# A change to a kernel

A Trainium2 kernel in raw Bass. Each change is traced through the code before it is run; then its result is given, and at the end why.

## The inputs

The reference program's inputs, by name, type and shape:

~~~text
L0_attn_X: float32 [4, 512, 512]
L0_attn_ln_w: float32 [512]
L0_attn_ln_b: float32 [512]
L0_attn_W_in: float32 [512, 1536]
L0_attn_W_out: float32 [512, 512]
L0_ffn_gate_w: float32 [512, 64]
L0_ffn_bias: float32 [64]
L0_ffn_w_gate: float32 [64, 512, 192]
L0_ffn_w_up: float32 [64, 512, 192]
L0_ffn_w_down: float32 [64, 192, 512]
L0_ffn_ws_gate: float32 [512, 192]
L0_ffn_ws_up: float32 [512, 192]
L0_ffn_ws_down: float32 [192, 512]
~~~

## The kernel

This version passes the check below. Parts that the changes do not touch are left out, as marked.

~~~python
from contextlib import ExitStack
import concourse.bass as bass
import numpy as np
from concourse import mybir
F32 = mybir.dt.float32
F32R = mybir.dt.float32r
BF16 = mybir.dt.bfloat16
U32 = mybir.dt.uint32
ALU = mybir.AluOpType
ACT = mybir.ActivationFunctionType
AX = mybir.AxisListType.X
D = 512
T = 2048
NT = 16
B = 4
S = 512
NH = 16
DH = 32
E = 64
K = 6
F = 192
FH = 96
CAP = 96
NG = 8
KG = 4
ROW = D + E
EPS = 1e-5
BIG = 3.0e38
SM = float(1.0 / np.sqrt(np.float32(DH)))
C_ID, C_UT, C_LM, C_IE, C_RB, C_TK, C_N = 0, 128, 256, 320, 384, 448, 464
# ... lines 31 to 47 left out
class Queues:
    def __init__(self, nc, ctx):
        self.items = {n: [] for n in ("pe", "act", "dve", "pool", "sp")}
        self.sem = {n: ctx.enter_context(nc.semaphore("done_" + n)) for n in self.items}
# ... lines 52 to 54 left out
    def op(self, eng, fn, *waits):
        self.count[eng] += 1
        self.items[eng].append((fn, waits, self.sem[eng], 1))
        return ("done_" + eng, self.sem[eng], self.count[eng])
    def quiet(self, eng, fn, *waits):
        self.items[eng].append((fn, waits, None, 0))
    def dma(self, eng, name, sem, fn, *waits):
        self.dma_count[name] = self.dma_count.get(name, 0) + 16
        self.items[eng].append((fn, waits, sem, 16))
        self.dma_last[name] = (name, sem, self.dma_count[name])
        return self.dma_last[name]
    def wait(self, eng, *waits):
        self.items[eng].append((None, waits, None, 0))
    def all_done(self):
        return [("done_" + n, self.sem[n], v) for n, v in self.count.items() if v] + list(self.dma_last.values())
    def emit(self, eng, e):
        seen = {}
        for fn, waits, sem, by in self.items[eng]:
            for w in waits:
                for name, s, v in (w if isinstance(w, list) else [w]):
                    if seen.get(name, 0) < v:
                        e.wait_ge(s, v)
                        seen[name] = v
            if fn is not None:
                ins = fn(e)
                if sem is not None:
                    ins.then_inc(sem, by)
def macaron_kernel(nc, X_in, ln_w, ln_b, W_in, W_out, gate_w, bias, w_gate, w_up, w_down,
                   ws_gate, ws_up, ws_down, consts, rope, out):
    x_rows = X_in.rearrange("b s d -> (b s) d")
    o_rows = out.rearrange("b s d -> (b s) d")
    with ExitStack() as ctx:
        base = 16 * 1024 + 128
        names = {}
        def at(name, off, shape, dt=F32):
            names[name] = names.get(name, 0) + 1
            return nc.alloc_sbuf_tensor_at(f"{name}_{names[name]}", shape, dt, offset=base + off)
        def sem(name):
            return ctx.enter_context(nc.semaphore(name))
        KB = 1024
        X = at("X", 0, [128, NT, D])
        cst = at("cst", 32 * KB, [128, C_N])
        utb = at("utb", 34 * KB, [128, 128], BF16)
        onb = at("onb", 34 * KB + 256, [128, 128], BF16)
        biasb = at("biasb", 34 * KB + 512, [128, E])
        lnw = at("lnw", 34 * KB + 768, [128, 4])
        lnb = at("lnb", 34 * KB + 800, [128, 4])
        gw = at("gw", 35 * KB, [128, 4, E])
        wsgu = at("wsgu", 36 * KB, [128, 4, 2, F])
        wsd = at("wsd", 42 * KB, [128, 2, D])
        A0 = 46 * KB
        ident = cst[:, C_ID:C_ID + 128]
        ps = [ctx.enter_context(nc.psum_tensor(f"ps{i}", [128, 2, 512], F32)) for i in range(4)]
        def bank(i):
            return ps[i // 2][:, i % 2, :]
        q = Queues(nc, ctx)
        op, dma = q.op, q.dma
        s_x = [sem(f"s_x{g}") for g in range(4)]
        s_c = sem("s_c")
# ... lines 114 to 128 stand in the diff
        tcb = op("dve", lambda e: e.memset(onb[:, :], 1.0))
        t_x = [tx[i // 4] for i in range(NT)]
        def rstd(src_var, ve, sq, r, t, wait):
            a = op("dve", lambda e: e.tensor_scalar(ve, src_var, EPS, None, ALU.add), wait)
            b = op("act", lambda e: e.activation(sq, ve, ACT.Sqrt), a)
            c = op("dve", lambda e: e.reciprocal(r, sq), b)
            c = op("dve", lambda e: e.tensor_tensor(t, r, r, ALU.mult), c)
            c = op("dve", lambda e: e.tensor_tensor(t, t, ve, ALU.mult), c)
# ... lines 137 to 150 stand in the diff
            osb = [at("osb", o + 6144 + j * 2048, [CAP, D]) for j in range(3)]
            A2 = A1 + 40 * KB
            R = [at(f"R{j}", A2 + 4 * KB * j, [128, NT, E]) for j in range(7)]
            keyT = at("keyT", A2 + 32 * KB, [128, T // 2])
            sgs = at("sgs", A2 + 36 * KB, [FH, 2, S])
            hTs = at("hTs", A2 + 40 * KB, [FH, 2, S])
            A3 = A2 + 44 * KB
            BS = at("BS", A3, [128, NT, 6])
            MV = at("MV", A3 + 384, [128, NT, 2])
            VE = at("VE", A3 + 512, [128, NT])
            SQ = at("SQ", A3 + 576, [128, NT])
            RS = at("RS", A3 + 640, [128, NT])
            TM = at("TM", A3 + 704, [128, NT])
            V8 = at("V8", A3 + 768, [128, NT, 8])
            I8 = at("I8", A3 + 1280, [128, NT, 8], U32)
            i6 = at("i6", A3 + 2304, [128, NT])
            den = at("den", A3 + 2368, [128, NT])
            lst = at("lst", A3 + 2432, [128, CAP])
            cand = at("cand", A3 + 2816, [E, 2 * CAP])
            first = at("first", A3 + 3584, [E, CAP])
            tok = at("tok", A3 + 3968, [CAP, E], U32)
            tokf = at("tokf", A3 + 4224, [CAP, E])
            assert A3 + 4480 <= 207 * KB
            xn_d = nc.dram_tensor(f"xn_d{n}", [T, ROW], F32, kind="Internal").ap()
# ... lines 175 to 181 stand in the diff
                gu, wd = ring[x % NR]
                nm, s = f"ring{n}_{x % NR}", s_ring[x % NR]
# ... lines 184 to 189 stand in the diff
                tiles = range(4 * g, 4 * g + 4)
                for i in tiles:
                    tb[i] = op("dve", lambda e, i=i: e.bn_stats(BS[:, i, :], X[:, i, :]), t_x[i])
                for i in tiles:
                    tb[i] = op("dve", lambda e, i=i: e.bn_aggr(MV[:, i, :], BS[:, i, :]), tb[i])
                gs = slice(4 * g, 4 * g + 4)
                tr = rstd(MV[:, gs, 1], VE[:, gs], SQ[:, gs], RS[:, gs], TM[:, gs], tb[4 * g + 3])
                for i in tiles:
                    w = [t_evT[i - 4], t_xnd[i - 4]] if i >= 4 else []
                    tn = op("dve", lambda e, i=i: e.tensor_scalar(XN[:, i % 4, :], X[:, i, :], MV[:, i, 0:1], RS[:, i:i + 1],
                                                                  ALU.subtract, ALU.mult), tr, *w)
                    t_xnd[i] = dma("act", f"xn{n}_{i % 4}", s_xn[i % 4], lambda e, i=i: e.dma_start(
                        xn_d[128 * i:128 * i + 128, 0:D], XN[:, i % 4, :]), tn)
                    w = [t_evT[i - 2]] if i >= 2 else []
                    for c in range(4):
                        tt = op("pe", lambda e, i=i, c=c: e.transpose(bank(i % 2)[:, 128 * c:128 * c + 128], XN[:, i % 4, c:D:4], ident),
                                tn, tc, *w)
                    t_evT[i] = op("act", lambda e, i=i: e.copy(xnT[:, :, 128 * i:128 * i + 128],
                                                               bank(i % 2).rearrange("p (c t) -> p c t", c=4)), tt)
# ... lines 209 to 215 stand in the diff
                for j in range(4):
                    for c in range(4):
                        t_up[gq] = op("pe", lambda e, j=j, c=c: e.matmul(
                            bank(4 + j)[0:FH, :], wsgu[:, c, j // 2, FH * (j % 2):FH * (j % 2) + FH],
                            xnT[:, c, S * gq:S * gq + S], start=(c == 0), stop=(c == 3)), tfw, t_evT[4 * gq + 3], *w)
            def shared_act(gq):
                w = [t_hs[gq - 1]] if gq else []
                a = op("act", lambda e: e.activation(sgs[:, :, :], ps[2][0:FH, :, :], ACT.Silu), t_up[gq], *w)
                w = [t_dn[gq - 1]] if gq else []
                t_hs[gq] = op("dve", lambda e: e.tensor_tensor(hTs[:, :, :], sgs[:, :, :], ps[3][0:FH, :, :], ALU.mult), a, *w)
            def shared_down(gq):
                for j in range(4):
                    i = 4 * gq + j
                    w = [t_shc[i - 2]] if i >= 2 else [t_evT[NT - 1]]
                    for h in range(2):
                        t_dn[gq] = op("pe", lambda e, j=j, i=i, h=h: e.matmul(
                            bank(i % 2), hTs[:, h, 128 * j:128 * j + 128], wsd[0:FH, h, :],
                            start=(h == 0), stop=(h == 1)), t_hs[gq], *w)
                    w = [t_sh[i - 4]] if i >= 4 else [t_xnd[NT - 4 + i]]
                    t_shc[i] = op("act", lambda e, i=i: e.activation(XN[:, i % 4, :], bank(i % 2), ACT.Copy, scale=0.5), t_dn[gq], *w)
                    t_sh[i] = op("pool", lambda e, i=i: e.tensor_tensor(X[:, i, :], X[:, i, :], XN[:, i % 4, :], ALU.add), t_shc[i])
                    w_out.append(dma("act", f"y{n}", s_y, lambda e, i=i: e.dma_start(y[128 * i:128 * i + 128, :], X[:, i, :]), t_sh[i]))
# ... lines 238 to 240 left out
            bE = lambda ap: ap.unsqueeze(2).to_broadcast([128, NT, E])
            cE = lambda o: cst[:, o:o + 64].unsqueeze(1).to_broadcast([128, NT, E])
            dv = lambda fn, *w: op("dve", fn, *w)
            TT = lambda o, a, b, f: (lambda e: e.tensor_tensor(o, a, b, f))
            shared_up(0)
            t_sc = op("act", lambda e: e.activation(SC.rearrange("p (a i) e -> p a (i e)", a=2), ps[1][:, :, :], ACT.Sigmoid), t_lg[NT - 1])
# ... lines 247 to 249 left out
            t = dv(TT(SB, SC, biasb[:, :].unsqueeze(1).to_broadcast([128, NT, E]), ALU.add), t_sc, tc)
# ... lines 251 to 265 left out
            t = dv(TT(gsum, h3, l3, ALU.add), t)
            G3 = gsum.rearrange("p (i g) -> p i g", g=NG)
            ga = G3.unsqueeze(2).to_broadcast([128, NT, NG, NG])
            gb = G3.unsqueeze(3).to_broadcast([128, NT, NG, NG])
# ... lines 270 to 272 left out
            t = dv(TT(P2, P2, cE(C_LM), ALU.mult), t)
            t = dv(TT(P1, P1, P2, ALU.add), t)
            t = dv(lambda e: e.tensor_reduce(rank, grp(P1), AX, ALU.add), t)
            t = dv(lambda e: e.tensor_scalar(msk, rank, float(KG), None, ALU.is_lt), t)
            t = dv(lambda e: e.tensor_scalar(neg, msk, BIG, -BIG, ALU.mult, ALU.add), t)
            bg = lambda ap: ap.unsqueeze(2).to_broadcast([128, 128, 8])
            t = dv(TT(grp(P1), s8, bg(msk), ALU.mult), t)
            t = dv(TT(grp(P1), grp(P1), bg(neg), ALU.add), t)
            shared_act(1)
            for i in range(NT):
                tv = dv(lambda e, i=i: e.max(V8[:, i, :], P1[:, i, :]), t)
            for i in range(NT):
                ti = dv(lambda e, i=i: e.max_index(I8[:, i, :], V8[:, i, :], P1[:, i, :]), tv)
# ... lines 286 to 288 left out
            t3 = dv(TT(P3, P1, bE(V8[:, :, K - 1]), ALU.is_gt), t)
            t = dv(TT(P2, P2, SEL, ALU.mult), t)
            t_sel = dv(TT(SEL, P2, P3, ALU.add), t, t3)
            t_key = dv(lambda e: e.scalar_tensor_tensor(
                out=P1, in0=SEL, scalar=float(T), in1=cst[:, C_TK:C_TK + 16].unsqueeze(2).to_broadcast([128, NT, E]),
                op0=ALU.mult, op1=ALU.add), t_sel)
            for i in range(8):
                tp = op("pe", lambda e, i=i: e.transpose(bank(2 + i // 4)[:, 128 * (i % 4):128 * (i % 4) + 128],
                                                         flat(P1)[:, 128 * i:128 * i + 128], ident), t_key, t_sc)
            shared_up(2)
            shared_down(1)
            t = dv(TT(P2, SC, SEL, ALU.mult), t_sel)
            t = dv(lambda e: e.tensor_reduce(den[:, :], P2, AX, ALU.add), t)
            t = dv(lambda e: e.reciprocal(den[:, :], den[:, :]), t)
            t = dv(lambda e: e.scalar_tensor_tensor(out=W, in0=P2, scalar=1.25, in1=bE(den[:, :]), op0=ALU.mult, op1=ALU.mult), t)
            t_wd = dma("act", f"w{n}", s_w, lambda e: e.dma_start(xn_d[:, D:ROW].rearrange("(i p) e -> p i e", p=128), W), t)
            t_kT = dv(lambda e: e.tensor_copy(keyT[:, :].rearrange("p (a b) -> p a b", a=2), ps[1][:, :, :]), tp)
            shared_act(2)
            t = t_kT
            for r in range(CAP // 8):
                t = dv(lambda e, r=r: e.max(lst[:, 8 * r:8 * r + 8], keyT[:, :]), t)
                if r < CAP // 8 - 1:
# ... lines 311 to 314 left out
                    shared_act(3)
            dv(lambda e: e.tensor_copy(cand[:, 0:CAP], lst[0:E, :]), t)
            t = dv(lambda e: e.tensor_copy(cand[:, CAP:2 * CAP], lst[E:128, :]), t)
            for r in range(CAP // 8):
                t = dv(lambda e, r=r: e.max(first[:, 8 * r:8 * r + 8], cand[:, :]), t)
                if r < CAP // 8 - 1:
                    t = dv(lambda e, r=r: e.match_replace(cand[:, :], first[:, 8 * r:8 * r + 8], cand[:, :], 0.0), t)
            tp = op("pe", lambda e: e.transpose(bank(2)[0:CAP, 0:E], first[:, :], cst[0:E, C_ID:C_ID + E]), t, t_kT)
            t = dv(lambda e: e.tensor_scalar(tokf[:, :], bank(2)[0:CAP, 0:E], float(T), float(T), ALU.is_gt, ALU.mult), tp)
            t_tok = dv(lambda e: e.scalar_tensor_tensor(out=tok[:, :], in0=tokf[:, :], scalar=float(T), in1=bank(2)[0:CAP, 0:E],
                                                        op0=ALU.add, op1=ALU.subtract), t)
# ... lines 326 to 336 stand in the diff
                if x < E:
# ... lines 338 to 344 stand in the diff
                if 0 <= x < E:
                    gu, wd = ring[x % NR]
                    w = [t_h[x - 2]] if x >= 2 else []
                    for j in range(4):
                        for c in range(4):
                            t_gu[x] = op("pe", lambda e, x=x, gu=gu, j=j, c=c: e.matmul(
                                bank(2 + x % 2)[0:FH, CAP * j:CAP * j + CAP], gu[:, c, j // 2, FH * (j % 2):FH * (j % 2) + FH],
                                bufT[x % 2][:, c, :], start=(c == 0), stop=(c == 3)), t_bT[x], t_ring[x], *w)
                    w = [t_h[x - 2]] if x >= 2 else []
                    a = op("act", lambda e, x=x: e.activation(sg[x % 2][:, :, :].rearrange("p a b -> p (a b)"),
                                                              bank(2 + x % 2)[0:FH, 0:2 * CAP], ACT.Silu), t_gu[x], *w)
                    w = [t_d[x - 2]] if x >= 2 else []
                    t_h[x] = op("dve", lambda e, x=x: e.tensor_tensor(
                        hT[x % 2][:, :, :].rearrange("p a b -> p (a b)"), sg[x % 2][:, :, :].rearrange("p a b -> p (a b)"),
                        bank(2 + x % 2)[0:FH, 2 * CAP:4 * CAP], ALU.mult), a, *w)
                x = st - 2
                if 0 <= x < E:
                    gu, wd = ring[x % NR]
                    w = [t_ev[x - 2]] if x >= 2 else [t_hs[3]]
                    for h in range(2):
                        t_d[x] = op("pe", lambda e, x=x, wd=wd, h=h: e.matmul(bank(4 + x % 2)[0:CAP, :], hT[x % 2][:, h, :], wd[:, h, :],
# ... lines 366 to 590 stand in the diff
        block = ctx.enter_context(nc.Block())
        block.sync(lambda e: q.emit("sp", e))
        block.scalar(lambda e: q.emit("act", e))
        block.vector(lambda e: q.emit("dve", e))
        block.gpsimd(lambda e: q.emit("pool", e))
        block.tensor(lambda e: q.emit("pe", e))
_INS = ["L0_attn_X", "L0_attn_ln_w", "L0_attn_ln_b", "L0_attn_W_in", "L0_attn_W_out", "L0_ffn_gate_w", "L0_ffn_bias",
        "L0_ffn_w_gate", "L0_ffn_w_up", "L0_ffn_w_down", "L0_ffn_ws_gate", "L0_ffn_ws_up", "L0_ffn_ws_down"]
def kernel(**inputs):
    import concourse.bacc as bacc
    from concourse.bass_utils import run_bass_kernel_spmd
    nc = bacc.Bacc("TRN2", target_bir_lowering=False, num_devices=1)
    given = {n: np.ascontiguousarray(inputs[n]) for n in _INS}
    given["consts"], given["rope"] = shape_constants()
    arrays, args = {}, []
    for n, a in given.items():
        arrays["in_" + n] = a
        args.append(nc.dram_tensor("in_" + n, a.shape, mybir.dt.from_np(a.dtype), kind="ExternalInput").ap())
    args.append(nc.dram_tensor("out_0", (B, S, D), F32, kind="ExternalOutput").ap())
# ... lines 610 to 612 left out
~~~

## The check

Each version is built for the chip and then run in the instruction-level simulator with its race detector on. The run must end, and the outputs must be finite and agree with the reference within bounds. A version can fail by a data race, a semaphore race, a deadlock, NaN or inf, wrong values, a read of memory that it has not written, or a refusal by the build. The simulator fills memory that was never written with NaN and refuses most reads of bytes that still belong to an earlier tile. The race detector takes semaphore waits and drains, with what follows from them, as order. Queue order serves between TensorE's matmuls and transposes, except in the row-tile case below; on another engine it does not order a compute instruction's write after an earlier compute instruction's read, whatever the distance. It also counts as data races, when nothing orders them, two engines on one PSUM bank and 32-partition quadrant, reads included; two matmuls from different row tiles of one tiling mode into one bank and quadrant; and two Pool instructions in which different Q7 cores both read or both write the same 16 partitions, the cores being counted from each operand's start partition. A wait on an engine's compute instruction covers its earlier compute instructions. Most reads of SBUF or PSUM bytes last written under another tensor's name are refused, padding included.

## Change 1, to the kernel above

~~~diff
--- before.py
+++ after.py
@@ -114,15 +114,15 @@
         s_ln = sem("s_ln")
         s_fw = sem("s_fw")
         s_aw = sem("s_aw")
+        AW = 156 * KB
+        win = at("win", AW, [128, 4, 3 * D])
+        wout = at("wout", AW + 24 * KB, [128, 4, D])
+        rp = at("rp", AW + 32 * KB, [128, 2, S])
         tx = [dma("sp", f"x{g}", s_x[g], lambda e, g=g: e.dma_start(
             X[:, 4 * g:4 * g + 4, :], x_rows[512 * g:512 * g + 512, :].rearrange("(i p) d -> p i d", p=128)))
             for g in range(4)]
         tc = dma("act", "c", s_c, lambda e: e.dma_start(cst[:, :], consts))
         tc = dma("act", "c", s_c, lambda e: e.dma_start(biasb[:, :], bias.partition_broadcast(128)))
-        tc = dma("act", "c", s_c, lambda e: e.dma_start(gw[:, :, :], gate_w.rearrange("(p c) n -> p c n", c=4)))
-        tfw = dma("act", "fw", s_fw, lambda e: e.dma_start(wsgu[:, :, 0, :], ws_gate.rearrange("(p c) n -> p c n", c=4)))
-        tfw = dma("act", "fw", s_fw, lambda e: e.dma_start(wsgu[:, :, 1, :], ws_up.rearrange("(p c) n -> p c n", c=4)))
-        tfw = dma("act", "fw", s_fw, lambda e: e.dma_start(wsd[0:FH, :, :], ws_down.rearrange("(c p) n -> p c n", c=2)))
         tln = dma("act", "ln", s_ln, lambda e: e.dma_start(lnw[:, :], ln_w.rearrange("(p c) -> p c", c=4)))
         tln = dma("act", "ln", s_ln, lambda e: e.dma_start(lnb[:, :], ln_b.rearrange("(p c) -> p c", c=4)))
         op("dve", lambda e: e.tensor_copy(utb[:, :], cst[:, C_UT:C_UT + 128]), tc)
@@ -137,14 +137,14 @@
             c = op("dve", lambda e: e.tensor_scalar(t, t, -0.5, 1.5, ALU.mult, ALU.add), c)
             return op("dve", lambda e: e.tensor_tensor(r, r, t, ALU.mult), c)
         def ffn(n, t_x, y):
-            NR = 7
+            NR, NB = 7, 6
             ring = [(at("gu", A0 + r * 10 * KB, [128, 4, 2, F]), at("wd", A0 + r * 10 * KB + 6 * KB, [FH, 2, D]))
                     for r in range(NR)]
             A1 = A0 + 70 * KB
             xnT = at("xnT", A1, [128, 4, T])
             XN = at("XN", A1 + 32 * KB, [128, 4, D])
-            buf = [at("buf", A1 + j * 2304, [CAP, ROW]) for j in range(4)]
-            o = A1 + 4 * 2304
+            buf = [at("buf", A1 + j * 2304, [CAP, ROW]) for j in range(NB)]
+            o = A1 + NB * 2304
             bufT = [at("bufT", o + j * 1536, [128, 4, CAP]) for j in range(2)]
             sg = [at("sg", o + 3072 + j * 768, [FH, 2, CAP]) for j in range(2)]
             hT = [at("hT", o + 4608 + j * 768, [FH, 2, CAP]) for j in range(2)]
@@ -175,7 +175,7 @@
             s_ring = [sem(f"s_ring{n}_{r}") for r in range(NR)]
             s_xn = [sem(f"s_xn{n}_{r}") for r in range(4)]
             s_w = sem(f"s_w{n}")
-            s_buf = [sem(f"s_buf{n}_{r}") for r in range(4)]
+            s_buf = [sem(f"s_buf{n}_{r}") for r in range(NB)]
             s_out = sem(f"s_out{n}")
             s_y = sem(f"s_y{n}")
             def load(x, *waits):
@@ -184,6 +184,10 @@
                 dma("sp", nm, s, lambda e: e.dma_start(gu[:, :, 0, :], w_gate[x].rearrange("(p c) f -> p c f", c=4)), *waits)
                 dma("sp", nm, s, lambda e: e.dma_start(gu[:, :, 1, :], w_up[x].rearrange("(p c) f -> p c f", c=4)))
                 return dma("sp", nm, s, lambda e: e.dma_start(wd[:, :, :], w_down[x].rearrange("(c p) h -> p c h", c=2)))
+            tfw = dma("act", "fw", s_fw, lambda e: e.dma_start(gw[:, :, :], gate_w.rearrange("(p c) n -> p c n", c=4)))
+            tfw = dma("act", "fw", s_fw, lambda e: e.dma_start(wsgu[:, :, 0, :], ws_gate.rearrange("(p c) n -> p c n", c=4)))
+            tfw = dma("act", "fw", s_fw, lambda e: e.dma_start(wsgu[:, :, 1, :], ws_up.rearrange("(p c) n -> p c n", c=4)))
+            tfw = dma("act", "fw", s_fw, lambda e: e.dma_start(wsd[0:FH, :, :], ws_down.rearrange("(c p) n -> p c n", c=2)))
             t_ring = {x: load(x) for x in range(NR)}
             tb, t_evT, t_lg, t_xnd = {}, {}, {}, {}
             for g in range(4):
@@ -209,7 +213,7 @@
                     for c in range(4):
                         t_lg[i] = op("pe", lambda e, i=i, c=c: e.matmul(
                             bank(2 + i // 8)[:, 64 * (i % 8):64 * (i % 8) + 64],
-                            xnT[:, c, 128 * i:128 * i + 128], gw[:, c, :], start=(c == 0), stop=(c == 3)), t_evT[i])
+                            xnT[:, c, 128 * i:128 * i + 128], gw[:, c, :], start=(c == 0), stop=(c == 3)), t_evT[i], tfw)
             t_hs, t_up, t_sh, t_dn, t_shc, w_out = {}, {}, {}, {}, {}, []
             def shared_up(gq):
                 w = [t_hs[gq - 1]] if gq else []
@@ -326,11 +330,11 @@
             shared_down(3)
             t_buf, t_bT, t_gu, t_h, t_d, t_ev, t_out = {}, {}, {}, {}, {}, {}, {}
             def gather(x):
-                w = [t_ev[x - 4]] if x >= 4 else [t_tok, t_wd, t_up[3]] + [t_xnd[i] for i in range(NT - 4, NT)]
-                t_buf[x] = dma("pool", f"buf{n}_{x % 4}", s_buf[x % 4], lambda e: e.indirect_dma_start(
-                    out=buf[x % 4][:, :], out_offset=None, in_=xn_d, in_offset=bass.IndirectOffsetOnAxis(ap=tok[:, x:x + 1], axis=0),
+                w = [t_ev[x - NB]] if x >= NB else [t_tok, t_wd, t_up[3]] + [t_xnd[i] for i in range(NT - 4, NT)]
+                t_buf[x] = dma("pool", f"buf{n}_{x % 4}", s_buf[x % NB], lambda e: e.indirect_dma_start(
+                    out=buf[x % NB][:, :], out_offset=None, in_=xn_d, in_offset=bass.IndirectOffsetOnAxis(ap=tok[:, x:x + 1], axis=0),
                     bounds_check=T - 1, oob_is_err=True), *w)
-            for x in range(4):
+            for x in range(NB):
                 gather(x)
             for st in range(E + 2):
                 x = st
@@ -338,7 +342,7 @@
                     w = [t_bT[x - 2]] if x >= 2 else [t_shc[NT - 1]]
                     for c in range(4):
                         tt = op("pe", lambda e, x=x, c=c: e.transpose(bank(x % 2)[:, CAP * c:CAP * c + CAP],
-                                                                      buf[x % 4][:, c:D:4], cst[0:CAP, C_ID:C_ID + CAP]), t_buf[x], *w)
+                                                                      buf[x % NB][:, c:D:4], cst[0:CAP, C_ID:C_ID + CAP]), t_buf[x], *w)
                     w = [t_gu[x - 2]] if x >= 2 else []
                     t_bT[x] = op("act", lambda e, x=x: e.copy(bufT[x % 2][:, :, :], bank(x % 2)[:, 0:4 * CAP].rearrange("p (c t) -> p c t", c=4)), tt, *w)
                 x = st - 1
@@ -366,225 +370,206 @@
                                                                             start=(h == 0), stop=(h == 1)), t_h[x], *w)
                     w = [t_out[x - 3]] if x >= 3 else []
                     t_ev[x] = op("dve", lambda e, x=x: e.tensor_scalar(osb[x % 3][:, :], bank(4 + x % 2)[0:CAP, :],
-                                                                       buf[x % 4][:, D + x:D + x + 1], None, ALU.mult), t_d[x], *w)
+                                                                       buf[x % NB][:, D + x:D + x + 1], None, ALU.mult), t_d[x], *w)
+                    if x + NB < E:
+                        gather(x + NB)
                     t_out[x] = dma("pool", f"out{n}", s_out, lambda e, x=x: e.indirect_dma_start(
                         out=y, out_offset=bass.IndirectOffsetOnAxis(ap=tok[:, x:x + 1], axis=0), in_=osb[x % 3][:, :], in_offset=None,
                         bounds_check=T - 1, oob_is_err=True, compute_op=ALU.add), t_ev[x], *(w_out[-1:] if x == 0 else [t_out[x - 1]]))
                     if x + NR < E:
                         t_ring[x + NR] = load(x + NR, t_d[x])
-                    if x + 4 < E:
-                        gather(x + 4)
             return t_out[E - 1]
         def phase():
             done = q.all_done()
             for n in q.items:
                 q.wait(n, done)
-        def attention(t_x):
-            win = at("win", A0, [128, 4, 3 * D])
-            wout = at("wout", A0 + 24 * KB, [128, 4, D])
-            rp = at("rp", A0 + 32 * KB, [128, 2, S])
-            xT = at("xT", A0 + 36 * KB, [128, 4, S])
-            Z = at("Z", A0 + 44 * KB, [128, 2, D])
-            ZH = at("ZH", A0 + 48 * KB, [128, 2, D])
-            V = at("V", A0 + 52 * KB, [128, 4, NH, 64])
-            HI = at("HI", A0 + 68 * KB, [128, 4, S], F32R)
-            LO = at("LO", A0 + 76 * KB, [128, 4, S], F32R)
-            Qs = at("Qs", A0 + 84 * KB, [98, 8, S], F32R)
-            Ks = at("Ks", A0 + 100 * KB, [98, 8, S], F32R)
-            PT = [at("PT", A0 + 116 * KB + 4 * KB * j, [128, 2, S]) for j in range(4)]
-            cT = at("cT", A0 + 132 * KB, [128, 4, S])
-            t1 = at("t1", A0 + 140 * KB, [128, 2, S])
-            t2 = at("t2", A0 + 144 * KB, [128, 2, S])
-            RD = at("RD", A0 + 148 * KB, [128, 2, S])
-            Mx = at("Mx", A0 + 152 * KB, [128, 4, 8])
-            mh = at("mh", A0 + 153 * KB, [8, 2, S], F32R)
-            BS = at("BS", A0 + 157 * KB, [128, 4, 6])
-            MV = at("MV", A0 + 157 * KB + 96, [128, 4, 2])
-            sc4 = [at("sc4", A0 + 157 * KB + 128 + 32 * j, [128, 4]) for j in range(4)]
-            s_st = sem("s_st")
-            s_m = sem("s_m")
-            taw = dma("sp", "aw", s_aw, lambda e: e.dma_start(win[:, :, :], W_in.rearrange("(p c) n -> p c n", c=4)))
-            taw = dma("sp", "aw", s_aw, lambda e: e.dma_start(wout[:, :, :], W_out.rearrange("(c p) n -> p c n", c=4)))
-            taw = dma("sp", "aw", s_aw, lambda e: e.dma_start(rp[:, :, :], rope))
-            op("dve", lambda e: e.memset(V[:, :, :, 32:64], 1.0))
-            t_one = op("dve", lambda e: e.memset(Ks[96:98, :, :].bitcast(F32), 1.0))
-            mx = [None]
-            st = {"ring01": [None, None], "xT": [], "V": [], "hilo": None, "stack": None, "t1": [None, None], "pt": [None] * 4,
-                  "ctx": [None, None], "cT": [], "S": [None, None], "m": None, "Z": [None, None], "zh": [None, None], "mx": None}
+        def attention(t_x, taw):
+            AT = 35 * KB
+            St = [at("St", AT + 16 * KB * j, [98, 2, 4, S], F32R) for j in range(3)]
+            xT = [at("xT", AT + 48 * KB + 8 * KB * j, [128, 4, S]) for j in range(2)]
+            V = [at("V", AT + 64 * KB + 8 * KB * j, [128, 4, D]) for j in range(2)]
+            NP = 6
+            PT = [at("PT", AT + 80 * KB + 4 * KB * j, [128, 2, S]) for j in range(NP)]
+            HI = at("HI", AT + 104 * KB, [128, 2, S], F32R)
+            LO = at("LO", AT + 108 * KB, [128, 2, S], F32R)
+            cT = at("cT", AT + 112 * KB, [128, 4, S])
+            o = AW + 36 * KB
+            mh = at("mh", o, [4, 2, S], F32R)
+            t1 = at("t1", o + 4 * KB, [128, S])
+            t2 = at("t2", o + 6 * KB, [128, S])
+            ZH = [at("ZH", o + 8 * KB + 2 * KB * j, [128, D]) for j in range(2)]
+            RD = at("RD", o + 12 * KB, [128, S])
+            o += 14 * KB
+            on = at("on", o, [128, 32])
+            Mx = at("Mx", o + 128, [128, 4, 4])
+            BS = at("BS", o + 192, [128, 4, 6])
+            MV = at("MV", o + 288, [128, 4, 2])
+            VE, SQ, RS, TM, R2, OP, NM = [at("sm", o + 320 + 32 * j, [128, 4])[:, :] for j in range(7)]
+            s_st = [sem(f"s_st{j}") for j in range(3)]
+            s_m = [sem(f"s_m{j}") for j in range(3)]
+            NU = 4 * B
+            t_on = op("dve", lambda e: e.memset(on[:, :], 1.0))
+            for j in range(3):
+                t_on = op("dve", lambda e, j=j: e.memset(St[j][96:98, 1, :, :].bitcast(F32), 1.0))
+            free = [None, None]
             turn = [0]
             def take():
+                turn[0] += 1
                 j = turn[0] % 2
-                turn[0] += 1
-                return j, ([st["ring01"][j]] if st["ring01"][j] else [])
-            w_ = lambda *xs: [x for x in xs if x]
-            t_xo = {}
-            def prepare(b):
-                tb = {}
-                VE, SQ, RS, TM = [a[:, :] for a in sc4]
-                tr = None
+                return j, ([free[j]] if free[j] else [])
+            t_stat, t_xT, t_V, t_hl, t_st, t_max, t_md, t_rows = {}, {}, {}, {}, {}, {}, {}, {}
+            t_zh, t_xz, t_P, t_S, t_ST, t_exp, t_pv, t_nrm, t_O, t_xo, t_Vmm = {}, {}, {}, {}, {}, {}, {}, {}, {}, {}, {}
+            got = lambda d, k: [d[k]] if k in d else []
+            last = {"zh": [None, None], "t": None}
+            def stats(b):
                 for j in range(4):
-                    tb[j] = op("dve", lambda e, j=j: e.bn_stats(BS[:, j, :], X[:, 4 * b + j, :]), t_x[4 * b + j], *w_(st["mx"]))
+                    t = op("dve", lambda e, j=j: e.bn_stats(BS[:, j, :], X[:, 4 * b + j, :]), t_x[4 * b + j])
                 for j in range(4):
-                    tb[j] = op("dve", lambda e, j=j: e.bn_aggr(MV[:, j, :], BS[:, j, :]), tb[j])
-                tr = rstd(MV[:, :, 1], VE, SQ, RS, TM, tb[3])
+                    t = op("dve", lambda e, j=j: e.bn_aggr(MV[:, j, :], BS[:, j, :]), t, *got(t_xz, 4 * b - 1))
+                t = rstd(MV[:, :, 1], VE, SQ, RS, TM, t)
+                t = op("dve", lambda e: e.tensor_tensor(R2, RS, RS, ALU.mult), t)
+                t = op("dve", lambda e: e.tensor_tensor(R2, R2, MV[:, :, 1], ALU.mult), t)
+                op("dve", lambda e: e.tensor_scalar(OP, RS, 1.0, None, ALU.add), t)
+                t3 = op("dve", lambda e: e.scalar_tensor_tensor(out=NM, in0=MV[:, :, 0], scalar=-1.0, in1=RS, op0=ALU.mult, op1=ALU.mult), t)
+                u = rstd(R2, VE, SQ, R2, TM, t3)
+                t_stat[b] = op("dve", lambda e: e.tensor_tensor(R2, R2, RS, ALU.mult), u)
+            def tile(i):
+                b, j = i // 4, i % 4
+                z = ZH[i % 2]
+                t_zh[i] = op("dve", lambda e: e.tensor_scalar(z[:, :], X[:, i, :], MV[:, j, 0:1], R2[:, j:j + 1], ALU.subtract, ALU.mult),
+                             t_stat[b], *got(t_xT, i - 2))
+                t_xz[i] = op("dve", lambda e: e.tensor_scalar(X[:, i, :], X[:, i, :], OP[:, j:j + 1], NM[:, j:j + 1], ALU.mult, ALU.add), t_zh[i])
+                bk, w = take()
+                for c in range(4):
+                    t = op("pe", lambda e, c=c: e.transpose(bank(bk)[:, 128 * c:128 * c + 128], z[:, c:D:4], ident), t_zh[i], *w)
+                for c in range(4):
+                    t_xT[i] = op("act", lambda e, c=c: e.activation(
+                        xT[b % 2][:, c, 128 * j:128 * j + 128], bank(bk)[:, 128 * c:128 * c + 128], ACT.Identity,
+                        bias=lnb[:, c:c + 1], scale=lnw[:, c:c + 1]), t, tln, *got(t_P, 4 * b - 5), *got(t_Vmm, 4 * b - 5))
+                free[bk] = t_xT[i]
+            def value(i):
+                b, j = i // 4, i % 4
+                bk, w = take()
+                for c in range(4):
+                    t_Vmm[i] = op("pe", lambda e, c=c: e.matmul(bank(bk), xT[b % 2][:, c, 128 * j:128 * j + 128], win[:, c, 2 * D:3 * D],
+                                                                start=(c == 0), stop=(c == 3)), t_xT[i], taw, *w)
+                t_V[i] = op("act", lambda e: e.copy(V[b % 2][:, j, :], bank(bk)), t_Vmm[i], *got(t_pv, (4 * b - 5, 3)))
+                free[bk] = t_V[i]
+            def project(u, k):
+                b, g = u // 4, u % 4
+                col = D * k + 128 * g
+                bk, w = take()
+                for c in range(4):
+                    t_P[u] = op("pe", lambda e, c=c: e.matmul(bank(bk), win[:, c, col:col + 128], xT[b % 2][:, c, :],
+                                                              start=(c == 0), stop=(c == 3)), t_xT[4 * b + 3], taw, *w)
+                w = [last["t"]] if last["t"] else []
+                a = op("dve", lambda e: e.stream_shuffle(t2[:, :], bank(bk), [i ^ 1 for i in range(32)]), t_P[u], *w)
+                a = op("pool", lambda e: e.tensor_tensor(t2[:, :], t2[:, :], rp[:, 1, :], ALU.mult), a, taw)
+                d = op("dve", lambda e: e.tensor_tensor(t1[:, :], bank(bk), rp[:, 0, :], ALU.mult), t_P[u], taw, *w)
+                free[bk] = d
+                d = op("pool", lambda e: e.tensor_tensor(t1[:, :], t1[:, :], t2[:, :], ALU.add), d, a)
+                h = op("act", lambda e: e.copy(HI[:, k, :], t1[:, :]), d, *got(t_st, u - 1))
+                t_hl[u] = op("dve", lambda e: e.tensor_tensor(LO[:, k, :], t1[:, :], HI[:, k, :].bitcast(F32), ALU.subtract), h, *got(t_st, u - 1))
+                last["t"] = t_hl[u]
+            def stack(u):
+                d = St[u % 3]
+                w = got(t_ST, u - 3)
+                q_, k_ = slice(0, 1), slice(1, 2)
                 for j in range(4):
-                    i = 4 * b + j
-                    tz = op("dve", lambda e, i=i, j=j: e.tensor_scalar(Z[:, j % 2, :], X[:, i, :], MV[:, j, 0:1], RS[:, j:j + 1],
-                                                                       ALU.subtract, ALU.mult), tr, *w_(st["Z"][j % 2]))
-                    t_xo[i] = op("pool", lambda e, i=i, j=j: e.tensor_tensor(X[:, i, :], X[:, i, :], Z[:, j % 2, :], ALU.add), tz)
-                    t = op("dve", lambda e, j=j: e.bn_stats(BS[:, j, :], Z[:, j % 2, :]), tz)
-                    t = op("dve", lambda e, j=j: e.bn_aggr(MV[:, j, :], BS[:, j, :]), t)
-                    t = rstd(MV[:, j:j + 1, 1], VE[:, j:j + 1], SQ[:, j:j + 1], RS[:, j:j + 1], TM[:, j:j + 1], t)
-                    th = op("dve", lambda e, j=j: e.tensor_scalar(ZH[:, j % 2, :], Z[:, j % 2, :], MV[:, j, 0:1], RS[:, j:j + 1],
-                                                                  ALU.subtract, ALU.mult), t, *w_(st["zh"][j % 2]))
-                    st["mx"] = th
-                    st["Z"][j % 2] = [th, t_xo[i]]
-                    bk, w = take()
-                    for c in range(4):
-                        tt = op("pe", lambda e, j=j, c=c, bk=bk: e.transpose(bank(bk)[:, 128 * c:128 * c + 128], ZH[:, j % 2, c:D:4], ident), th, *w)
-                    st["zh"][j % 2] = tt
-                    for c in range(4):
-                        te = op("act", lambda e, j=j, c=c, bk=bk: e.activation(
-                            xT[:, c, 128 * j:128 * j + 128], bank(bk)[:, 128 * c:128 * c + 128], ACT.Identity,
-                            bias=lnb[:, c:c + 1], scale=lnw[:, c:c + 1]), tt, tln, *st["xT"])
-                    st["ring01"][bk] = te
-                st["xTr"] = te
-                rd = []
-                for j in range(4):
-                    bk, w = take()
-                    for c in range(4):
-                        tt = op("pe", lambda e, j=j, c=c, bk=bk: e.matmul(bank(bk), xT[:, c, 128 * j:128 * j + 128], win[:, c, 2 * D:3 * D],
-                                                                          start=(c == 0), stop=(c == 3)), te, taw, *w)
-                    tv = op("act", lambda e, j=j, bk=bk: e.copy(V[:, j, :, 0:32], bank(bk).rearrange("p (h d) -> p h d", d=DH)), tt, *st["V"])
-                    st["ring01"][bk] = tv
-                st["Vr"] = tv
-            def project(b, hf):
-                for ch in range(4):
-                    col = D * (ch // 2) + 256 * hf + 128 * (ch % 2)
-                    bk, w = take()
-                    for c in range(4):
-                        tp = op("pe", lambda e, c=c, bk=bk, col=col: e.matmul(bank(bk), win[:, c, col:col + 128], xT[:, c, :],
-                                                                            start=(c == 0), stop=(c == 3)), st["xTr"], taw, *w)
-                    y = ch % 2
-                    w = w_(st["t1"][y])
-                    a = op("dve", lambda e, bk=bk, y=y: e.stream_shuffle(t2[:, y, :], bank(bk), [i ^ 1 for i in range(32)]), tp, *w)
-                    a = op("pool", lambda e, y=y: e.tensor_tensor(t2[:, y, :], t2[:, y, :], rp[:, 1, :], ALU.mult), a, taw)
-                    d = op("dve", lambda e, bk=bk, y=y: e.tensor_tensor(t1[:, y, :], bank(bk), rp[:, 0, :], ALU.mult), tp, taw, *w)
-                    st["ring01"][bk] = d
-                    d = op("pool", lambda e, y=y: e.tensor_tensor(t1[:, y, :], t1[:, y, :], t2[:, y, :], ALU.add), d, a)
-                    h = op("act", lambda e, y=y, ch=ch: e.copy(HI[:, ch, :], t1[:, y, :]), d, *w_(st["stack"]))
-                    l = op("dve", lambda e, y=y, ch=ch: e.tensor_tensor(LO[:, ch, :], t1[:, y, :], HI[:, ch, :].bitcast(F32), ALU.subtract),
-                           h, *w_(st["stack"]))
-                    st["t1"][y] = l
-                if hf == 1:
-                    st["xT"] = [tp]
-                st["hilo"] = l
-            def stack():
-                for dst, ch, parts in ((Qs, 0, (HI, HI, LO)), (Ks, 2, (HI, LO, HI))):
-                    for s_, src in enumerate(parts):
-                        for j in range(4):
-                            t = dma("sp", "st", s_st, lambda e, dst=dst, ch=ch, s_=s_, src=src, j=j: e.dma_start(
-                                dst[32 * s_:32 * s_ + 32, j::4, :].bitcast(F32), src[32 * j:32 * j + 32, ch:ch + 2, :].bitcast(F32)), st["hilo"], *w_(*st["S"]))
-                st["stack"] = t
-            def maxima():
-                tm = {}
-                for hl in range(8):
-                    for p2 in range(2):
-                        bk = 1 + (2 * hl + p2) % 2
-                        for y in range(2):
-                            qt = 2 * p2 + y
-                            t = op("pe", lambda e, bk=bk, y=y, hl=hl, qt=qt: e.matmul(
-                                ps[bk][:, y, :], Qs[0:96, hl, 128 * qt:128 * qt + 128], Ks[0:96, hl, :], start=True, stop=True),
-                                st["stack"], *w_(st["S"][bk - 1]))
-                        st["S"][bk - 1] = op("dve", lambda e, bk=bk, hl=hl, p2=p2: e.tensor_reduce(
-                            Mx[:, 2 * p2:2 * p2 + 2, hl], ps[bk][:, :, :], AX, ALU.max, negate=True), t, *w_(st["m"]))
-                return st["S"][1]
-            def rows(tm):
+                    for s_, src, x in ((0, HI, slice(0, 2)), (1, HI, q_), (1, LO, k_), (2, LO, q_), (2, HI, k_)):
+                        t_st[u] = dma("sp", f"st{u % 3}", s_st[u % 3], lambda e, j=j, s_=s_, src=src, x=x: e.dma_start(
+                            d[32 * s_:32 * s_ + 32, x, j, :].bitcast(F32), src[32 * j:32 * j + 32, x, :].bitcast(F32)), t_hl[u], *w)
+            def scores(u, j):
+                d, hl, p2 = St[u % 3], j // 2, j % 2
+                for y in range(2):
+                    qt = 2 * p2 + y
+                    t = op("pe", lambda e, y=y, qt=qt: e.matmul(ps[2][:, y, :], d[0:96, 0, hl, 128 * qt:128 * qt + 128], d[0:96, 1, hl, :],
+                                                                start=True, stop=True), t_st[u], *got(t_max, "last"))
+                t_max["last"] = t_max[u] = op("dve", lambda e: e.tensor_reduce(Mx[:, 2 * p2:2 * p2 + 2, hl], ps[2][:, :, :], AX, ALU.max, negate=True),
+                                              t, *got(t_rows, u - 1))
+            def rows(u):
                 bk, w = take()
                 for qt in range(4):
-                    t = op("pe", lambda e, qt=qt, bk=bk: e.transpose(bank(bk)[0:8, 128 * qt:128 * qt + 128], Mx[:, qt, :], ident), tm, *w)
-                st["m"] = t
-                a = op("act", lambda e, bk=bk: e.copy(mh[:, 0, :], bank(bk)[0:8, :]), t, *w_(st.get("md")))
-                d = op("dve", lambda e, bk=bk: e.tensor_tensor(mh[:, 1, :], bank(bk)[0:8, :], mh[:, 0, :].bitcast(F32), ALU.subtract), a)
-                st["ring01"][bk] = d
+                    t_rows[u] = op("pe", lambda e, qt=qt: e.transpose(bank(bk)[0:4, 128 * qt:128 * qt + 128], Mx[:, qt, :], ident), t_max[u], *w)
+                a = op("act", lambda e: e.copy(mh[:, 0, :], bank(bk)[0:4, :]), t_rows[u], *got(t_md, u - 1))
+                free[bk] = d = op("dve", lambda e: e.tensor_tensor(mh[:, 1, :], bank(bk)[0:4, :], mh[:, 0, :].bitcast(F32), ALU.subtract), a)
                 for j in range(2):
-                    st["md"] = dma("act", "m", s_m, lambda e, j=j: e.dma_start(Qs[96 + j:97 + j, :, :].bitcast(F32), mh[:, j, :].bitcast(F32)), d)
-            def heads(b, hf):
-                for pr in range(4):
-                    ck = pr % 2
-                    cb = bank(6 + ck)
-                    for p2 in range(2):
-                        for hh in range(2):
-                            hl = 2 * pr + hh
-                            bk = 1 + hh
-                            for y in range(2):
-                                kt = 2 * p2 + y
-                                t = op("pe", lambda e, bk=bk, y=y, hl=hl, kt=kt: e.matmul(
-                                    ps[bk][:, y, :], Ks[0:98, hl, 128 * kt:128 * kt + 128], Qs[0:98, hl, :], start=True, stop=True),
-                                    st["stack"], st["md"], t_one, *w_(st["S"][bk - 1]))
-                            z = 2 * p2 + hh
-                            st["S"][bk - 1] = op("act", lambda e, bk=bk, z=z: e.activation(
-                                PT[z][:, :, :], ps[bk][:, :, :], ACT.Exp, scale=SM), t, *w_(st["pt"][z]))
-                    for kt in range(4):
-                        for hh in range(2):
-                            z = 2 * (kt // 2) + hh
-                            h = 8 * hf + 2 * pr + hh
-                            t = op("pe", lambda e, kt=kt, hh=hh, z=z, h=h, cb=cb: e.matmul(
-                                cb[64 * hh:64 * hh + 64, :], V[:, kt, h, :], PT[z][:, kt % 2, :],
-                                start=(kt == 0), stop=(kt == 3), skip_group_check=True),
-                                st["S"][0], st["S"][1], st["Vr"], *(st["ctx"][ck] or []))
-                    for z in range(4):
-                        st["pt"][z] = t
-                    r = op("dve", lambda e, ck=ck, cb=cb: e.reciprocal(RD[:, ck, :], cb), t)
-                    done = []
-                    for hh in range(2):
-                        h = 8 * hf + 2 * pr + hh
-                        done.append(op("dve", lambda e, ck=ck, cb=cb, hh=hh, h=h: e.tensor_tensor(
-                            cT[32 * (h % 4):32 * (h % 4) + 32, h // 4, :], cb[64 * hh:64 * hh + 32, :],
-                            RD[64 * hh + 32:64 * hh + 64, ck, :], ALU.mult), r, *st["cT"]))
-                    st["ctx"][ck] = done
-                if hf == 1:
-                    st["V"] = [t]
-                    st["cT"] = []
-                st["cTr"] = done
-            def result(b):
-                for j in range(4):
-                    i = 4 * b + j
-                    bk, w = take()
-                    for c in range(4):
-                        t = op("pe", lambda e, j=j, c=c, bk=bk: e.matmul(bank(bk), cT[:, c, 128 * j:128 * j + 128], wout[:, c, :],
-                                                                        start=(c == 0), stop=(c == 3)), *st["cTr"], taw, *w)
-                    t_xo[i] = op("dve", lambda e, i=i, bk=bk: e.tensor_tensor(X[:, i, :], X[:, i, :], bank(bk), ALU.add), t, t_xo[i])
-                    st["ring01"][bk] = t_xo[i]
-                st["cT"] = [t]
-            steps = [(b, hf) for b in range(B) for hf in range(2)]
-            prepare(0)
-            project(0, 0)
-            stack()
-            for n, (b, hf) in enumerate(steps):
-                tm = maxima()
-                rows(tm)
-                if n + 1 < len(steps):
-                    nb, nh = steps[n + 1]
-                    if nh == 1:
-                        project(nb, 1)
-                heads(b, hf)
-                if n + 1 < len(steps):
-                    nb, nh = steps[n + 1]
-                    if nh == 0:
-                        prepare(nb)
-                        project(nb, 0)
-                    stack()
-                if hf == 1:
-                    result(b)
+                    t_md[u] = dma("sp", f"m{u % 3}", s_m[u % 3], lambda e, j=j: e.dma_start(
+                        St[u % 3][96 + j:97 + j, 0, :, :].bitcast(F32), mh[:, j, :].bitcast(F32)), d, *got(t_ST, u - 3))
+            def expo(u, j):
+                d, hl, p2 = St[u % 3], j % 4, j // 4
+                n = 8 * u + j
+                for y in range(2):
+                    kt = 2 * p2 + y
+                    t_ST[u] = op("pe", lambda e, y=y, kt=kt: e.matmul(ps[1][:, y, :], d[0:98, 1, hl, 128 * kt:128 * kt + 128], d[0:98, 0, hl, :],
+                                                                      start=True, stop=True), t_st[u], t_md[u], t_on, *got(t_exp, n - 1))
+                m = n - NP
+                t_exp[n] = op("act", lambda e: e.activation(PT[n % NP][:, :, :], ps[1][:, :, :], ACT.Exp, scale=SM), t_ST[u],
+                              *(got(t_pv, (m // 8, 2 * (m % 8 // 4) + 1)) if m >= 0 else []))
+            def weigh(u, kt):
+                b = u // 4
+                for what in range(2):
+                    for hl in range(4):
+                        n = 8 * u + 4 * (kt // 2) + hl
+                        h = 4 * (u % 4) + hl
+                        lhs = V[b % 2][:, kt, DH * h:DH * h + DH] if what == 0 else on[:, :]
+                        t_pv[u, kt] = op("pe", lambda e, what=what, hl=hl, lhs=lhs, n=n: e.matmul(
+                            ps[3][32 * hl:32 * hl + 32, what, :], lhs, PT[n % NP][:, kt % 2, :], start=(kt == 0), stop=(kt == 3),
+                            tile_position=(0, 32 * hl), skip_group_check=True),
+                            t_exp[n], t_V[4 * b + kt], t_on, *got(t_nrm, u - 1))
+            def norm(u):
+                r = op("dve", lambda e: e.reciprocal(RD[:, :], ps[3][:, 1, :]), t_pv[u, 3])
+                t_nrm[u] = op("dve", lambda e: e.tensor_tensor(cT[:, u % 4, :], ps[3][:, 0, :], RD[:, :], ALU.mult), r, *got(t_O, u // 4 - 1))
+            def result(i):
+                b, j = i // 4, i % 4
+                bk, w = take()
+                for c in range(4):
+                    t_O[b] = op("pe", lambda e, c=c: e.matmul(bank(bk), cT[:, c, 128 * j:128 * j + 128], wout[:, c, :],
+                                                              start=(c == 0), stop=(c == 3)), t_nrm[4 * b + 3], taw, *w)
+                free[bk] = t_xo[i] = op("dve", lambda e: e.tensor_tensor(X[:, i, :], X[:, i, :], bank(bk), ALU.add), t_O[b], t_xz[i])
+            stats(0)
+            for i in range(4):
+                tile(i)
+                value(i)
+            for u in range(-3, NU + 1):
+                if (u + 7) % 4 == 0 and 0 < (u + 7) // 4 < B:
+                    stats((u + 7) // 4)
+                b4 = u - 4 if u >= 4 and u % 4 == 0 else None
+                for j in range(8):
+                    if 0 <= u < NU:
+                        expo(u, j)
+                    if 0 <= u - 1 < NU and j < 2:
+                        weigh(u - 1, 2 + j)
+                        if j == 1:
+                            norm(u - 1)
+                    if j in (2, 3) and 0 <= u + 3 < NU:
+                        project(u + 3, j - 2)
+                        if j == 3:
+                            stack(u + 3)
+                    if 0 <= u + 1 < NU:
+                        for k in {0: (0, 1), 1: (2, 3), 2: (4,), 3: (5,), 4: (6,), 5: (7,)}.get(j, ()):
+                            scores(u + 1, k)
+                        if j == 6:
+                            rows(u + 1)
+                    if 0 <= u < NU and j in (4, 5):
+                        weigh(u, j - 4)
+                    if j == 5 and 4 <= u + 7 < NT:
+                        tile(u + 7)
+                    if j == 6 and 4 <= u + 4 < NT:
+                        value(u + 4)
+                    if b4 is not None and 4 <= j:
+                        result(b4 + j - 4)
             return [t_xo[i] for i in range(NT)]
         y_d = nc.dram_tensor("y_d", [T, D], F32, kind="Internal").ap()
         t_y = ffn(0, t_x, y_d)
         phase()
+        dma("sp", "aw", s_aw, lambda e: e.dma_start(win[:, :, :], W_in.rearrange("(p c) n -> p c n", c=4)))
+        dma("sp", "aw", s_aw, lambda e: e.dma_start(wout[:, :, :], W_out.rearrange("(c p) n -> p c n", c=4)))
+        taw = dma("sp", "aw", s_aw, lambda e: e.dma_start(rp[:, :, :], rope))
         s_y = [sem(f"s_yx{g}") for g in range(4)]
         t_x = [dma("sp", f"yx{g}", s_y[g], lambda e, g=g: e.dma_start(
             X[:, 4 * g:4 * g + 4, :], y_d[512 * g:512 * g + 512, :].rearrange("(i p) d -> p i d", p=128)), t_y) for g in range(4)]
-        t_x = attention([t_x[i // 4] for i in range(NT)])
+        t_x = attention([t_x[i // 4] for i in range(NT)], taw)
         phase()
         t_y = ffn(1, t_x, o_rows)
         q.wait("pool", t_y)
~~~

### Trace

1. Hunks in order.
- `AW = 156 * KB`: `win`, `wout` and `rp` are named at the top, at 156 to 192 KB. The loads of `gw`, `wsgu` and `wsd` leave the start.
- `NR, NB = 7, 6`: `buf` grows from 4 to 6 slots and `o` moves up.
- `s_buf` has NB semaphores.
- The four weight loads go into `ffn` under name "fw", semaphore `s_fw`. The logits matmul gains `tfw`.
- `gather`: slot and semaphore become `x % NB`; six gathers are primed. The transposes and `t_ev` index `buf[x % NB]`. The later gather moves ahead of `t_out`.
- `attention` is rewritten: `St`, `xT`, `V`, `PT`, tiled matmuls into `ps[3]`, and one semaphore per `St` slot. `W_in`, `W_out` and `rope` load after the first `phase()`.

2. Space in `ffn`. A0 = 46 KB, so A1 = 116 KB. Six `buf` slots take 6 * 2304 = 13824 bytes. From there `bufT`, `sg` and `hT` take 6144 bytes and `osb` 3 * 2048, ending at A1 + 26112. `XN` starts at A1 + 32768, so slots 4 and 5 stay within the bytes of `xnT`. A2 and A3 do not move, so the assert is unaffected.

3. Space in `attention`. AT = 35 KB: `St` 35 to 83, `xT` to 99, `V` to 115, `PT` to 139, `HI` to 143, `LO` to 147, `cT` to 155, which is below AW = 156 KB. `rp` ends at 192 KB, the small block starts at 206 KB, and its last tile ends 320 + 192 + 16 = 528 bytes later. With the base of 16512 the end is 210944 + 528 + 16512 = 227984, under the 229376 bytes (224 KiB) that the Trainium skill gives per partition. The tiles fit.

4. Are the weights there in the first `ffn`, and again in the second? `St` covers 35 to 83 KB, so it destroys `gw`, `wsgu` and `wsd`; the loads now stand inside `ffn` and are repeated after `phase()`. The logits matmul waits on the last `tfw`, which is 64 in the first call and 128 in the second, that is, all four loads. `gw` was formerly covered by `tc`; the added `tfw` replaces it. `shared_up` also has `tfw`, and `wsd` is read later on PE behind the same wait. This place is in order.

5. `gather` bookkeeping. The lines are `t_buf[x] = dma("pool", f"buf{n}_{x % 4}", s_buf[x % NB], ...)` and, in `dma`, `self.dma_count[name] = self.dma_count.get(name, 0) + 16` with the returned value `(name, sem, self.dma_count[name])`. The count is kept per name, while the increment goes to `sem`. The name goes by 4 and the semaphore by 6. By hand for n = 0:
- x = 0: name buf0_0, s_buf[0], value 16.
- x = 1, 2, 3: buf0_1, buf0_2, buf0_3; s_buf[1], [2], [3]; value 16 each.
- x = 4: name buf0_0, s_buf[4], value 32.
- x = 5: name buf0_1, s_buf[5], value 32.
- x = 6: name buf0_2, s_buf[0], value 32.
- x = 7: name buf0_3, s_buf[1], value 32.
- x = 10: name buf0_2, s_buf[4], value 48.

Gather 4 is the first to use s_buf[4], so that semaphore reaches 16 when it lands. Its consumer is told to wait for 32.

6. Could `emit` drop that wait? On PE, `seen` is keyed by name. At x = 0 it records buf0_0 = 16. At x = 4 the tuple is (buf0_0, s_buf[4], 32); 16 < 32, so `e.wait_ge(s, v)` is issued as s_buf[4] >= 32. Nothing else on PE raised buf0_0 to 32 beforehand: only x = 0, 4, 8 and so on carry that name. The wait stays.

7. Can s_buf[4] reach 32 by another gather? The indices with x % 6 == 4 are 4, 10, 16 and so on. Gather 10 is issued by `if x + NB < E: gather(x + NB)` at x = 4, with the wait `t_ev[x - NB]` = `t_ev[4]`. `t_ev[4]` needs `t_d[4]`, then `t_h[4]`, `t_gu[4]` and `t_bT[4]`, and `t_bT[4]` follows the transposes of x = 4, which carry `t_buf[4]`. That is a cycle: the transposes of expert 4 wait for an increment that only gather 10 gives, and gather 10 waits for expert 4's evacuation.

8. How far does the run get? Trips st = 0 to 3 transpose experts 0 to 3 with waits of 16 on s_buf[0] to s_buf[3], each met by its own gather. At st = 2, x = 0 finishes `t_ev[0]` and gather 6 follows; at st = 3 gather 7. At st = 4 the PE queue meets the transposes of x = 4 first, before the up matmuls of 3 and the down matmuls of 2. It stops there, so `t_ev[2]` never comes and gather 8 never starts on Pool. Everything then waits. The Trainium skill says a full count of 16 means one DMA has landed; no other increment reaches s_buf[4]. No timing changes this.

9. Could a race be reported before that? Gathers 0 to 5 write bytes that `xnT` held, and wait on `t_up[3]`, the last PE read of `xnT`; a wait on a PE instruction covers the earlier logits reads. Gather 6 writes slot 0 after `t_ev[0]`, which reads `buf[0]` last and follows the transposes. Its increment to s_buf[0] comes after PE's wait of 16 was met, since `t_ev[0]` depends on it. Moving the gather ahead of `t_out` on Pool changes only issue order: the out DMA reads `osb` and has its own waits. No race is found in this stretch.

10. Would the build refuse something in `attention`, since the build comes first? The column-tiled matmuls write `ps[3][32 * hl:32 * hl + 32, what, :]` with `tile_position=(0, 32 * hl)`, which is the match of start partition and column tile that the Trainium skill asks for; 512 fp32 columns are one bank. `scores` and `expo` contract over 96 and 98 partitions starting at 0, with both operands F32R. `stack` copies [32, 2, 512] or [32, 1, 512] on both sides; the `mh` rows carry 4 * 512 elements on each side. The Pool `tensor_tensor` operands `t1`, `t2` and `rp` are in SBUF, and each VectorE instruction has at most one PSUM tensor. No refusal shows.

11. Weighing. The `attention` part is not reached: the first `ffn` must end before `phase()`. The fault of steps 5 to 8 is certain on every schedule and met at st = 4 of the first `ffn`: the name's modulus stayed 4 while the semaphore's became 6. The forecast is a run that never ends, with PE waiting for s_buf[4] >= 32 while it stands at 16. The remaining doubt is an unseen builder refusal in the new attention code.

Verdict before the run: it deadlocks (chance of passing: 2 in 100).

### Result

The version deadlocked.

~~~text
DeadlockException: Deadlock detected!
simulate(): machine quiescent with 17 timeline(s) still parked — deadlock:
  Core 0: PL waits for DVE, DVE waits for ACT, ACT waits for PE, PE waits for PL.
  Core 0: PL is stuck at I-4877 (RegisterMove, just before kernel.py:334): done_dve (Sem102) is 198 and must be >= 200. DVE I-3005 (TensorTensor, kernel.py:361) would add 1, but DVE is stuck at it; 865 more instructions would add to it.
  Core 0: DVE is stuck at I-3005 (TensorTensor, kernel.py:361): done_act (Sem101) is 48 and must be >= 50. ACT I-1338 (TensorCopy, kernel.py:347) w
~~~

## Trying a fix

Steps 5 to 8 found it: PL's done_dve (198, needs 200) and DVE's done_act (48, needs 50) end at PE; the cut message omits PE's semaphore. The gather's name needs `x % NB`. Separately, `stack(u + 3)` overwrites `St[u % 3]` before `expo(u, 4)` to `expo(u, 7)`: it must follow them.

~~~diff
--- before.py
+++ after.py
@@ -332,5 +332,5 @@
             def gather(x):
                 w = [t_ev[x - NB]] if x >= NB else [t_tok, t_wd, t_up[3]] + [t_xnd[i] for i in range(NT - 4, NT)]
-                t_buf[x] = dma("pool", f"buf{n}_{x % 4}", s_buf[x % NB], lambda e: e.indirect_dma_start(
+                t_buf[x] = dma("pool", f"buf{n}_{x % NB}", s_buf[x % NB], lambda e: e.indirect_dma_start(
                     out=buf[x % NB][:, :], out_offset=None, in_=xn_d, in_offset=bass.IndirectOffsetOnAxis(ap=tok[:, x:x + 1], axis=0),
                     bounds_check=T - 1, oob_is_err=True), *w)
@@ -545,6 +545,6 @@
                     if j in (2, 3) and 0 <= u + 3 < NU:
                         project(u + 3, j - 2)
-                        if j == 3:
-                            stack(u + 3)
+                    if j == 7 and 0 <= u + 3 < NU:
+                        stack(u + 3)
                     if 0 <= u + 1 < NU:
                         for k in {0: (0, 1), 1: (2, 3), 2: (4,), 3: (5,), 4: (6,), 5: (7,)}.get(j, ()):
~~~

With one name per gather semaphore, experts 4 and 5 wait for 16 and each reuse adds 16. In attention, `stack(u + 3)` at j == 7 takes the final `t_ST[u]`, so its writes follow every `expo` read of that slot. The sp queue now holds the `rows(u + 1)` copies first; they depend only on earlier stacks, so no cycle appears. `project(u + 4)` still finds `t_st[u + 3]`. The column-tiled matmuls, never yet run, are the main remaining risk. Chance of passing: 83 in 100.

The patched version passed the check.

The run confirms that the deadlock is gone and that both hunks together pass; the patched version was not run on a chip. The rename cures the deadlock and keeps six slots. No run tested either hunk alone, so the `St` fault rests on the code. The move gives up the unsafe overlap with `expo(u, 4)` to `expo(u, 7)`; it also puts `stack(u + 3)` behind the `rows(u + 1)` copies on the sp queue, an order that the race does not call for. In the forecast, "they depend only on earlier stacks" is false: the `rows` copies also wait on `d` and `got(t_ST, u - 3)`.

## Why change 1 failed

The rule is in the code: `dma` counts per name, `emit` waits on the semaphore in the token, so every name must stand for one semaphore. Before the change, both indices went by 4, which kept the two together. A chip would hang too: the Trainium skill lists unsatisfiable semaphore waits as a cause of hangs.

The `St` move rests on another rule: a compute instruction's token covers that instruction and earlier compute instructions on that engine, not those added later.

The trace in hindsight. The forecast was right. Steps 5 to 8 decided it, and recounted they hold.

The result settles the doubt left by steps 10 and 11: the build accepted the program, so no refusal came first. Step 9 calls `t_up[3]` the last PE read of `xnT`, though the line that places `shared_up(3)` is left out. The failing version stopped in the first `ffn`, so its attention code ran first in the patched version. The trace looked there only for refusals and did not look at order: the wait of `stack(u + 3)` at `j == 3` leaves out half of the `expo` reads of its slot. No run showed that race, since the patched version already had the move.

To carry over. When a change alters how many buffers or semaphores rotate, and a helper keeps its expected count under a separate name, check that name and semaphore use the same modulus, and run the count by hand to the first index where the two differ.
